# A change to a kernel

A Trainium2 kernel in raw Bass. Each change is traced through the code before it is run; then its result is given, and at the end why.

## The inputs

The reference program's inputs, by name, type and shape:

~~~text
x: float32 [4, 256, 256]
fside_BxS2xS2_0: float32 [4, 256, 256]
ctx_1024: float32 [4, 256, 128]
L0_attn_w_q: float32 [256, 256]
L0_attn_w_k: float32 [256, 256]
L0_attn_w_v: float32 [256, 256]
L0_attn_w_o: float32 [256, 256]
L0_ffn_W1: float32 [1024, 256]
L0_ffn_W2: float32 [256, 1024]
L0_ffn_W3: float32 [1024, 256]
~~~

## The kernel

This version passes the check below. Parts that the changes do not touch are left out, as marked.

~~~python
import concourse.bass as bass
from concourse import mybir
from contextlib import ExitStack
def postln_decoder_layer(
    nc: bass.Bass,
    x_rows: bass.AP,
    x_cols: bass.AP,
    w_qkv: bass.AP,
    w_o: bass.AP,
    w_gate_up: bass.AP,
    w_down: bass.AP,
    side_rows: bass.AP,
    side_cols: bass.AP,
    ctx_rows: bass.AP,
    ctx_cols: bass.AP,
    hadamard: bass.AP,
    identity: bass.AP,
    head_onehot: bass.AP,
    out: bass.AP,
):
    f32, f32r, bf16, i16 = mybir.dt.float32, mybir.dt.float32r, mybir.dt.bfloat16, mybir.dt.int16
    ALU, ACT, AX = mybir.AluOpType, mybir.ActivationFunctionType, mybir.AxisListType
    P = 128
    B, S, D = 4, 256, 256
    H, HD = 16, 16
    I = 128
    F = 1024
    KT = D // P
    TT = S // P
    FT = F // P
    NP = FT // 2
    HG = 4
    NG = H // HG
    RING = 6
    CHUNKS = 2 * B
    TERMS = 4
    NB = 6
    NROW = HD * NB
    HH = H // 2
    SH = NROW + 2 * HH
    SCALE = HD ** -0.5
    EPS, LN_EPS, QMAX = 1e-6, 1e-5, 127.0
    ROUND = 12582912.0
    ctx = ExitStack()
    with ctx:
        def sb(name, shape, dt, into=ctx):
            return into.enter_context(nc.sbuf_tensor(name, shape, dt))
        def sem(name):
            return ctx.enter_context(nc.semaphore(name))
# ... lines 50 to 70 left out
        minus_half = sb("minus_half", [P, 2], f32)
# ... lines 72 to 91 left out
        x2 = [sb(f"x2_{i}", [P, TT, D], f32) for i in range(2)]
        x2t_hi = sb("x2t_hi", [P, KT, S], f32r)
        x2t_lo = sb("x2t_lo", [P, KT, S], f32r)
        pre3 = sb("pre3", [P, TT, D], f32)
        stats3 = sb("stats3", [P, TT, 6], f32)
        meanvar3 = sb("meanvar3", [P, TT, 2], f32)
        vareps3 = sb("vareps3", [P, TT], f32)
        rstd3 = sb("rstd3", [P, TT], f32)
        y_sb = sb("y_sb", [P, TT, D], f32)
# ... lines 101 to 114 left out
        w2_hi = sb("w2_hi", [P, FT, D], f32r)
        w2_lo = sb("w2_lo", [P, FT, D], f32r)
# ... lines 117 to 122 left out
        gate = sb("gate", [P, FT, S], f32)
        hidden = sb("hidden", [P, 2, 2 * S], f32)
        hid_hi = sb("hid_hi", [P, FT, S], f32r)
        hid_lo = sb("hid_lo", [P, FT, S], f32r)
        scratch = nc.dram_tensor("qk_scratch", (CHUNKS, 2, P, NB, S), bf16, kind="Internal").ap()
        banks = [ctx.enter_context(nc.psum_tensor(f"bank{i}", [P, 512], f32)) for i in range(8)]
        score_ps, turned_ps, pv_ps, mlp_ps, ffn_ps = banks[0:2], banks[2:4], banks[4], banks[5], banks[6:8]
# ... lines 130 to 141 left out
        out_written = sem("out_written")
# ... lines 143 to 149 left out
        scores_done, max_done = sem("scores_done"), sem("max_done")
        shift_made, shift_turned, shift_read, shift_placed = (
            sem("shift_made"), sem("shift_turned"), sem("shift_read"), sem("shift_placed"))
        turned_done, exp_done = sem("turned_done"), sem("exp_done")
        pv_done, pv_read, heads_done = sem("pv_done"), sem("pv_read"), sem("heads_done")
# ... lines 155 to 163 left out
        up_done, hid_made, silu_made, act_made, act_turned = (
            sem("up_done"), sem("hid_made"), sem("silu_made"), sem("act_made"), sem("act_turned"))
        down_done, var2, rstd2, x2_done, x2_turned, x2_hi, x2_lo = (
            sem("down_done"), sem("var2"), sem("rstd2"), sem("x2_done"), sem("x2_turned"), sem("x2_hi"), sem("x2_lo"))
        w1_hi_made, w1_lo_made = sem("w1_hi_made"), sem("w1_lo_made")
        had_done, had_copied, butterfly, w2_hi_made, w2_lo_made = (
            sem("had_done"), sem("had_copied"), sem("butterfly"), sem("w2_hi_made"), sem("w2_lo_made"))
        gate_done, gate_copied, gate_silu = sem("gate_done"), sem("gate_copied"), sem("gate_silu")
        lin_done, hidden_made, hidden_hi, hidden_lo = (
            sem("lin_done"), sem("hidden_made"), sem("hidden_hi"), sem("hidden_lo"))
        ffn_done, ffn_read, var3, rstd3_made, y_done = (
            sem("ffn_done"), sem("ffn_read"), sem("var3"), sem("rstd3_made"), sem("y_done"))
        dve_step, act_step = sem("dve_step"), sem("act_step")
        block = ctx.enter_context(nc.Block())
        W_PARTS = (slice(0, D), slice(D, 2 * D), slice(2 * D, 3 * D))
        X_PARTS = (slice(0, S), slice(S, 2 * S), slice(2 * S, B * S))
        def rounds(slot):
            for h in range(H):
                slot(-1, h)
            for r in range(B + 2):
                for h in range(H):
                    slot(r, h)
            for h in range(3):
                slot(B + 2, h)
        def mlp_step(r, h):
            b, step = divmod(H * r + h - 1, H)
            return (b - 1, step) if 1 <= b <= B else (None, None)
        def ffn_step(r, h):
            return [(b, n) for b, n in ((r - 3, h + H), (r - 2, h)) if 0 <= b < B and n < H + 3]
        G_SLOTS, U_SLOTS, D_SLOTS = (2, 4, 5, 6), (8, 10, 11, 12), (14, 16)
        MERGE_SLOTS = (7, 9, 13, 17)
        def qk_bank(i):
            return banks[4 + i] if i < 4 else banks[5 + (i - 4) % 3]
        def v_bank(b):
            return banks[2 + b] if b < 2 else banks[4 + b]
        @block.sync
        def _(sp):
            xt_v = x_cols.rearrange("(k p) n -> p k n", p=P)
            for c, toks in enumerate(X_PARTS):
                sp.dma_start(xt_raw[:, :, toks], xt_v[:, :, toks]).then_inc(xt_loaded[c], 16)
            def load_side(b):
                if b >= 2:
                    sp.wait_ge(inv2, b - 1)
                sp.dma_start(side_sb[b % 2][:], side_rows[b].rearrange("(t p) d -> p t d", p=P)) \
                    .then_inc(side_loaded[b % 2], 16)
                sp.dma_start(ctx_sb[b % 2][:], ctx_rows[b].rearrange("(t p) i -> p t i", p=P)) \
                    .then_inc(side_loaded[b % 2], 16)
            def write_terms(i):
                sp.wait_ge(term2, i + 1)
                terms = qk_terms[:, i % TERMS]
                q_rows, k_rows = scratch[i, 0], scratch[i, 1]
                for dst, src in ((q_rows[:, 0:3], terms[:, 0:1, 0].broadcast_to([P, 3, S])),
                                 (q_rows[:, 3:5], terms[:, 1:2, 0].broadcast_to([P, 2, S])),
                                 (q_rows[:, 5:6], terms[:, 2:3, 0]),
                                 (k_rows[:, 0:3], terms[:, 0:3, 1]),
                                 (k_rows[:, 3:5], terms[:, 0:2, 1]),
                                 (k_rows[:, 5:6], terms[:, 0:1, 1])):
                    sp.dma_start(dst, src).then_inc(chunk_written[i], 16)
            def load_stacks(i):
                b, hf = divmod(i, 2)
                sp.wait_ge(chunk_written[i], 16 * NB)
                if b >= 2:
                    sp.wait_ge(turned_done, H * (b - 2) + HH * (hf + 1))
                for e, stack in enumerate((q_stack, k_stack)):
                    sp.dma_start(stack[b % 2][0:NROW, hf * HH:(hf + 1) * HH, :],
                                 scratch[i, e].rearrange("(h d) e n -> (d e) h n", d=HD)) \
                        .then_inc(stacks_loaded[b % 2][hf], 16)
            for i in range(4):
                write_terms(i)
                load_stacks(i)
            sp.dma_start(side_t[:], side_cols.rearrange("b (k p) o -> p (b k) o", p=P)).then_inc(cols_loaded, 16)
            sp.dma_start(ctx_t[:], ctx_cols.rearrange("b i d -> i b d")).then_inc(cols_loaded, 16)
            sp.dma_start(x_tok[:], x_rows.rearrange("(t p) d -> p t d", p=P)).then_inc(x_loaded, 16)
            sp.dma_start(wo_sb[:], w_o.rearrange("g p n -> p g n")).then_inc(wo_loaded, 16)
            load_side(0)
            load_side(1)
            for i in range(4, CHUNKS):
                write_terms(i)
            for i in range(4, CHUNKS):
                load_stacks(i)
                if i % 2:
                    load_side(i // 2)
            for b in range(B):
                sp.wait_ge(y_done, b + 1)
                sp.dma_start(out[b * S:(b + 1) * S, :].rearrange("(t p) d -> p t d", p=P), y_sb[:]) \
                    .then_inc(out_written, 16)
            sp.wait_ge(out_written, 16 * B)
        @block.gpsimd
        def _(pool):
            nc.gpsimd.memset(ones[:], 1.0)
            nc.gpsimd.memset(half[:], 0.5)
            nc.gpsimd.memset(minus_half[:], -0.5).then_inc(consts_made, 1)
            nc.gpsimd.memset(v_ext[:, :, :, HD:32], 1.0).then_inc(v_ones, 1)
            pool.wait_ge(consts_made, 1)
            def power(done, value, src, dst, exponent, made):
                pool.wait_ge(done, value)
                nc.gpsimd.tensor_tensor(dst, src, exponent, ALU.pow).then_inc(made, 1)
            pool.wait_ge(const_loaded, 32)
# ... lines 262 to 267 left out
            def split_w1(j):
                pool.wait_ge(w1_hi_made, j + 1)
                nc.gpsimd.tensor_tensor(w1_lo[:, j, :], w1_raw[:, j % 2, :], w1_hi[:, j, :].bitcast(f32),
                                        ALU.subtract).then_inc(w1_lo_made, 1)
            def butterfly_half(n):
                stage, minus = divmod(n, 2)
                src, dst = ((w2_a, w2_b), (w2_b, w2_a), (w2_a, w2_b))[stage]
                w = 1 << stage
                s = src[:].rearrange("p (g two n) d -> p g two (n d)", two=2, n=w)
                d = dst[:].rearrange("p (g two n) d -> p g two (n d)", two=2, n=w)
                if stage == 0:
                    pool.wait_ge(had_copied, NP)
                else:
                    pool.wait_ge(butterfly, 2 * stage)
                nc.gpsimd.tensor_tensor(d[:, :, minus], s[:, :, 0], s[:, :, 1],
                                        ALU.subtract if minus else ALU.add).then_inc(butterfly, 1)
            def round_part(inv, value, width, made):
                pool.wait_ge(inv, value)
                for i in range(TT):
                    last = nc.gpsimd.tensor_scalar(rounded[:, i, 0:width], scaled[:, i, 0:width], qinv[:, i:i + 1],
                                                   ROUND, ALU.mult, ALU.add)
                last.then_inc(made, 1)
            W1_SLOTS = ((0, 12), (0, 13), (1, 6), (1, 7))
            BUTTERFLY_SLOTS = ((0, 14), (0, 15), (1, 0), (1, 2), (1, 4), (1, 5))
            W2_SLOTS = ((1, 8), (1, 11))
            def slot(r, h):
                b, step = mlp_step(r, h)
                if step == 1:
                    power(var1, b + 1, vareps[:], rstd[:], minus_half[:], rstd1)
                if step == 3:
                    power(ratio1, b + 1, ratio[:], smooth[:, 1, :], half[:], root1)
                if step == 5:
                    round_part(inv1, b + 1, D, xround1)
                if step == 9:
                    power(ratio2, b + 1, ratio[:, 0:1], smooth[:, 1, 0:1], half[:, 0:1], root2)
                if step == 11:
                    round_part(inv2, b + 1, I, xround2)
                if step == 13:
                    power(var2, b + 1, vareps[:], rstd[:], minus_half[:], rstd2)
                if (r, h) in W1_SLOTS:
                    split_w1(W1_SLOTS.index((r, h)))
                if (r, h) in BUTTERFLY_SLOTS:
                    butterfly_half(BUTTERFLY_SLOTS.index((r, h)))
                if (r, h) in W2_SLOTS:
                    j = W2_SLOTS.index((r, h))
                    part = slice(j * FT // 2, (j + 1) * FT // 2)
                    pool.wait_ge(w2_hi_made, 1)
                    nc.gpsimd.tensor_tensor(w2_lo[:, part, :], w2_b[:, part, :], w2_hi[:, part, :].bitcast(f32),
                                            ALU.subtract).then_inc(w2_lo_made, 1)
                for b, n in ffn_step(r, h):
                    if n - 1 in U_SLOTS:
                        p = U_SLOTS.index(n - 1)
                        pool.wait_ge(hidden_hi, NP * b + p + 1)
                        if p == 0 and b:
                            pool.wait_ge(ffn_done, b)
                        hi = hid_hi[:, 2 * p:2 * p + 2, :].bitcast(f32).rearrange("p t n -> p (t n)")
                        nc.gpsimd.tensor_tensor(hid_lo[:, 2 * p:2 * p + 2, :].rearrange("p t n -> p (t n)"),
                                                hidden[:, p % 2, :], hi, ALU.subtract).then_inc(hidden_lo, 1)
                    if n == H + 1:
                        power(var3, b + 1, vareps3[:], rstd3[:], minus_half[:], rstd3_made)
            rounds(slot)
        @block.scalar
        def _(act):
            w_v = w_qkv.rearrange("(k p) n -> p k n", p=P)
            for i, cols in enumerate(W_PARTS):
                act.dma_start(wqkv_raw[:, :, cols], w_v[:, :, cols]).then_inc(wqkv_loaded[i], 16)
            act.dma_start(ident[:], identity).then_inc(const_loaded, 16)
            act.dma_start(onehot[NROW:SH, :], head_onehot).then_inc(const_loaded, 16)
            def w_high(i):
                act.wait_ge(wqkv_loaded[i], 16)
                nc.scalar.activation(wqkv_hi[:, :, W_PARTS[i]], wqkv_raw[:, :, W_PARTS[i]], ACT.Copy).then_inc(w_hi, 1)
            def x_high(c):
                act.wait_ge(xt_loaded[c], 16)
                nc.scalar.activation(xt_hi[:, :, X_PARTS[c]], xt_raw[:, :, X_PARTS[c]], ACT.Copy).then_inc(x_hi, 1)
            def q_term0(i):
                act.wait_ge(qk_done, i + 1)
                if i >= TERMS:
                    act.wait_ge(chunk_written[i - TERMS], 16 * NB)
                nc.scalar.activation(qk_terms[:, i % TERMS, 0].rearrange("p e n -> p (e n)"), qk_bank(i)[:],
                                     ACT.Copy).then_inc(term0, 1)
            def q_term1(i):
                act.wait_ge(rest, i + 1)
                nc.scalar.activation(qk_terms[:, i % TERMS, 1].rearrange("p e n -> p (e n)"), qk_rest[:, i % 2, :],
                                     ACT.Copy).then_inc(term1, 1)
            def copy_v(i):
                act.wait_ge(v_done, i + 1)
                if i == 0:
                    act.wait_ge(v_ones, 1)
                nc.scalar.activation(v_ext[:, 2 * i:2 * i + 2, :, 0:HD],
                                     v_bank(i)[:].rearrange("p (t h d) -> p t h d", t=2, d=HD),
                                     ACT.Copy).then_inc(v_copied, 1)
            w_high(0)
            x_high(0)
# ... lines 361 to 373 left out
            def load_w1(j):
                if j >= 2:
                    act.wait_ge(w1_lo_made, j - 1)
                act.dma_start(w1_raw[:, j % 2, :], w_gate_up[j // KT, (j % KT) * P:(j % KT + 1) * P, :]) \
                    .then_inc(w1_loaded[j % 2], 16)
            def quantise(inv, value, width, rounded_made, wrow, wcopied):
                act.wait_ge(inv, value)
                for i in range(TT, 2 * TT):
                    last = nc.scalar.activation(rounded[:, i, 0:width], scaled[:, i, 0:width], ACT.Copy,
                                                bias=ROUND, scale=qinv[:, i:i + 1])
                last.then_inc(rounded_made, 1)
                act.wait_ge(wrow, value)
                nc.scalar.activation(wscale_row[:], mlp_ps[:, 0:D], ACT.Copy).then_inc(wcopied, 1)
            def slot(r, h):
                b, step = mlp_step(r, h)
                if step == 5:
                    quantise(inv1, b + 1, D, round1, wrow1, wcopied1)
                if step == 6:
                    act.wait_ge(qturned1, b + 1)
                    nc.scalar.activation(quant_t[:].rearrange("p k n -> p (k n)"), mlp_ps[:].bitcast(bf16),
                                         ACT.Copy).then_inc(qcopied1, 1)
                if step == 11:
                    quantise(inv2, b + 1, I, round2, wrow2, wcopied2)
                if step == 12:
                    act.wait_ge(qturned2, b + 1)
                    nc.scalar.activation(quant_t[:, 0, :], mlp_ps[:, 0:256].bitcast(bf16),
                                         ACT.Copy).then_inc(qcopied2, 1)
                if step == 15:
                    act.wait_ge(x2_turned, b + 1)
                    nc.scalar.activation(x2t_hi[:].rearrange("p k n -> p (k n)"), mlp_ps[:],
                                         ACT.Copy).then_inc(x2_hi, 1)
                if 0 <= r < B:
                    g = H * r + h
# ... lines 407 to 409 left out
                    nc.scalar.activation(probs[:, g % RING, :], turned_ps[g % 2][:], ACT.Exp,
                                         scale=SCALE).then_inc(exp_done, 1)
                if r == 0:
                    if 1 <= h <= 4:
# ... lines 414 to 430 left out
                if (r, h) in ((0, 12), (0, 13), (1, 5), (1, 6)):
                    j = ((0, 12), (0, 13), (1, 5), (1, 6)).index((r, h))
                    act.wait_ge(w1_loaded[j % 2], 16 * (j // 2 + 1))
                    nc.scalar.activation(w1_hi[:, j, :], w1_raw[:, j % 2, :], ACT.Copy).then_inc(w1_hi_made, 1)
                if r == 0 and 12 <= h < 12 + NP:
                    j = h - 12
                    act.wait_ge(had_done, j + 1)
                    nc.scalar.activation(w2_a[:, 2 * j:2 * j + 2, :].rearrange("p t d -> p (t d)"),
                                         ffn_ps[j % 2][:], ACT.Copy).then_inc(had_copied, 1)
                if (r, h) == (1, 7):
                    act.wait_ge(butterfly, 6)
                    nc.scalar.activation(w2_hi[:], w2_b[:], ACT.Copy).then_inc(w2_hi_made, 1)
                if step == 7:
                    act.wait_ge(hid_made, b + 1)
                    nc.scalar.activation(silu_q[:], hid_q[:, :, 0:I], ACT.Silu).then_inc(silu_made, 1)
                for b, n in ffn_step(r, h):
                    if n in G_SLOTS:
                        p = G_SLOTS.index(n)
                        act.wait_ge(gate_done, NP * b + p + 1)
                        if p == 0 and b:
                            act.wait_ge(hidden_made, NP * b)
                        if p == 0 and b == 0:
                            act.wait_ge(butterfly, 6)
                        nc.scalar.activation(gate[:, 2 * p:2 * p + 2, :].rearrange("p t n -> p (t n)"),
                                             ffn_ps[(9 * b + p) % 2][:], ACT.Copy).then_inc(gate_copied, 1)
                    if n == 8:
                        act.wait_ge(gate_copied, NP * (b + 1))
                        nc.scalar.activation(gate[:], gate[:], ACT.Silu).then_inc(gate_silu, 1)
                    if n - 1 in U_SLOTS:
                        p = U_SLOTS.index(n - 1)
                        act.wait_ge(hidden_made, NP * b + p + 1)
                        if p == 0 and b:
                            act.wait_ge(ffn_done, b)
                        nc.scalar.activation(hid_hi[:, 2 * p:2 * p + 2, :].rearrange("p t n -> p (t n)"),
                                             hidden[:, p % 2, :], ACT.Copy).then_inc(hidden_hi, 1)
            rounds(slot)
        @block.vector
        def _(dve):
            steps = [0]
            def then(ins):
                steps[0] += 1
                ins.then_inc(dve_step, 1)
                dve.wait_ge(dve_step, steps[0])
            def w_low(i):
                cols = W_PARTS[i]
                dve.wait_ge(w_hi, i + 1)
                nc.vector.tensor_tensor(wqkv_lo[:, :, cols], wqkv_raw[:, :, cols], wqkv_hi[:, :, cols].bitcast(f32),
                                        ALU.subtract).then_inc(w_lo, 1)
            def x_low(c):
                toks = X_PARTS[c]
                dve.wait_ge(x_hi, c + 1)
                nc.vector.tensor_tensor(xt_lo[:, :, toks], xt_raw[:, :, toks], xt_hi[:, :, toks].bitcast(f32),
                                        ALU.subtract).then_inc(x_lo, 1)
            def q_rest(i):
                dve.wait_ge(term0, i + 1)
                nc.vector.tensor_tensor(qk_rest[:, i % 2, :], qk_bank(i)[:],
                                        qk_terms[:, i % TERMS, 0].rearrange("p e n -> p (e n)"),
                                        ALU.subtract).then_inc(rest, 1)
            def q_term2(i):
                dve.wait_ge(term1, i + 1)
                nc.vector.tensor_tensor(qk_terms[:, i % TERMS, 2].rearrange("p e n -> p (e n)"), qk_rest[:, i % 2, :],
                                        qk_terms[:, i % TERMS, 1].rearrange("p e n -> p (e n)"),
                                        ALU.subtract).then_inc(term2, 1)
                dve.wait_ge(term2, i + 1)
            w_low(0)
# ... lines 496 to 509 left out
            def invert_weight_maxima():
                dve.wait_ge(cols_loaded, 32)
                then(nc.vector.tensor_reduce(out=inv_side[:].rearrange("p b k -> p (b k)"), in_=side_t[:], axis=AX.X,
                                             op=ALU.max, apply_absolute_value=True))
                then(nc.vector.tensor_reduce(out=inv_ctx[:], in_=ctx_t[:], axis=AX.X, op=ALU.max,
                                             apply_absolute_value=True))
                then(nc.vector.tensor_scalar_max(inv_side[:], inv_side[:], EPS))
                then(nc.vector.tensor_scalar_max(inv_ctx[:], inv_ctx[:], EPS))
                then(nc.vector.reciprocal(inv_side[:], inv_side[:]))
                nc.vector.reciprocal(inv_ctx[:], inv_ctx[:]).then_inc(inv_made, 1)
                dve.wait_ge(inv_made, 1)
            def normalise(src, st, mv, ve, var_made):
                for t in range(TT):
                    last = nc.vector.bn_stats(st[:, t, :], src[:, t, :])
                then(last)
                for t in range(TT):
                    last = nc.vector.bn_aggr(mv[:, t, :], st[:, t, :])
                then(last)
                nc.vector.tensor_scalar_add(ve[:], mv[:, :, 1], LN_EPS).then_inc(var_made, 1)
            def apply_norm(src, mv, rs, dst, done):
                for t in range(TT):
                    last = nc.vector.tensor_scalar(dst[:, t, :], src[:, t, :], mv[:, t, 0:1], rs[:, t:t + 1],
                                                   ALU.subtract, ALU.mult)
                last.then_inc(done, 1)
            def smoothing(turned, value, width, inverse, ratio_made):
                dve.wait_ge(turned, value)
                n = width // P
                then(nc.vector.tensor_reduce(out=amax[:, 0:n], in_=mlp_ps[:, 0:n * S].rearrange("p (k n) -> p k n", k=n),
                                             axis=AX.X, op=ALU.max, apply_absolute_value=True))
                nc.vector.scalar_tensor_tensor(ratio[:, 0:n], amax[:, 0:n], EPS, inverse, ALU.max,
                                               ALU.mult).then_inc(ratio_made, 1)
            def smoothing_factors(root, value, n, made):
                dve.wait_ge(root, value)
                then(nc.vector.tensor_scalar_max(smooth[:, 1, 0:n], smooth[:, 1, 0:n], EPS))
                nc.vector.reciprocal(smooth[:, 0, 0:n], smooth[:, 1, 0:n]).then_inc(made, 1)
            def scale_both(bcast, value, rows, weights, width, scale_made, inv_made_):
                dve.wait_ge(bcast, value)
                for e, src in enumerate((rows, weights)):
                    row = mlp_ps[:, e * width:(e + 1) * width]
                    last = nc.vector.tensor_tensor(scaled[:, TT * e:TT * e + TT, 0:width], src[:],
                                                   row[:, None, :].broadcast_to([P, TT, width]), ALU.mult)
                then(last)
                then(nc.vector.tensor_reduce(out=qmax[:], in_=scaled[:, :, 0:width], axis=AX.X, op=ALU.max,
                                             apply_absolute_value=True))
                nc.vector.tensor_scalar(qscale[:], qmax[:], EPS, 1.0 / QMAX, ALU.max, ALU.mult).then_inc(scale_made, 1)
                dve.wait_ge(scale_made, value)
                nc.vector.reciprocal(qinv[:], qscale[:]).then_inc(inv_made_, 1)
            def clip(done, value, width, made):
                dve.wait_ge(done, value)
                low = rounded[:].bitcast(i16).rearrange("p t (n two) -> p t n two", two=2)[:, :, 0:width, 0]
                nc.vector.tensor_scalar(quant[:, :, 0:width], low, QMAX, -QMAX, ALU.min, ALU.max).then_inc(made, 1)
            def slot(r, h):
                mlp_early(*mlp_step(r, h))
                b = r + 1
                if 0 <= b < B:
                    g = H * b + h
                    dve.wait_ge(scores_done, g + 1)
                    nc.vector.tensor_reduce(out=rowmax[:, b % 2, :, h],
                                            in_=score_ps[g % 2][:].rearrange("p (t n) -> p t n", t=TT),
                                            axis=AX.X, op=ALU.max).then_inc(max_done, 1)
                    if h % HH == HH - 1:
                        dve.wait_ge(max_done, g + 1)
                        hf = h // HH
                        heads = rowmax[:, b % 2, :, hf * HH:(hf + 1) * HH]
# ... lines 574 to 576 left out
                        nc.vector.scalar_tensor_tensor(shift[:, hf, :, HH:2 * HH], heads, -1.0, shift[:, hf, :, 0:HH],
                                                       ALU.mult, ALU.subtract).then_inc(shift_made, 1)
                if r == 0:
                    if h < 4:
# ... lines 581 to 595 left out
            def place_shift(b, hf):
                dve.wait_ge(shift_turned, 2 * b + hf + 1)
                nc.vector.tensor_copy(shift_rows[NROW:SH, :], pv_ps[NROW:SH, S:S + P].bitcast(bf16)) \
                    .then_inc(shift_read, 1)
                dve.wait_ge(shift_read, 2 * b + hf + 1)
                if b >= 2:
                    dve.wait_ge(turned_done, H * (b - 1))
                nc.vector.tensor_copy(q_stack[b % 2][NROW:SH, hf * HH:(hf + 1) * HH, :],
                                      shift_rows[NROW:SH, None, :].broadcast_to([2 * HH, HH, S])) \
                    .then_inc(shift_placed, 1)
                dve.wait_ge(shift_placed, 2 * b + hf + 1)
            def merge_heads(g):
                b, hg = divmod(g, NG)
                dve.wait_ge(pv_done, g + 1)
                nc.vector.transpose(o_turn[:].rearrange("p c r -> p (c r)"), pv_ps[:, 0:S]).then_inc(pv_read, 1)
                dve.wait_ge(pv_read, g + 1)
                then(nc.vector.reciprocal(o_rec[:], o_turn[:, :, HD]))
                then(nc.vector.tensor_tensor(o_turn[:, :, 0:HD], o_turn[:, :, 0:HD],
                                             o_rec[:, :, None].broadcast_to([P, S // 32, HD]), ALU.mult))
                if b:
                    dve.wait_ge(proj_done, b)
                nc.vector.transpose(o_heads[:, hg, :], o_turn[:].rearrange("p c r -> p (c r)")).then_inc(heads_done, 1)
                dve.wait_ge(heads_done, g + 1)
            def mlp_early(b, step):
# ... lines 620 to 640 left out
                if step == 8:
                    dve.wait_ge(silu_made, b + 1)
                    nc.vector.tensor_tensor(act_q[:], silu_q[:], hid_q[:, :, I:2 * I], ALU.mult).then_inc(act_made, 1)
                if step == 9:
                    smoothing(act_turned, b + 1, I, inv_ctx[:, b:b + 1], ratio2)
# ... lines 646 to 655 left out
                if step == 14:
                    dve.wait_ge(rstd2, b + 1)
                    if b >= 2:
                        dve.wait_ge(ffn_read, b - 1)
                    apply_norm(pre, meanvar, rstd, x2[b % 2], x2_done)
                if step == 15:
                    dve.wait_ge(x2_hi, b + 1)
                    nc.vector.tensor_tensor(x2t_lo[:].rearrange("p k n -> p (k n)"), mlp_ps[:],
                                            x2t_hi[:].bitcast(f32).rearrange("p k n -> p (k n)"),
                                            ALU.subtract).then_inc(x2_lo, 1)
            def mlp_late(b, step):
                if step == 3:
                    smoothing_factors(root1, b + 1, KT, smooth1)
                if step == 5:
                    dve.wait_ge(xround1, b + 1)
                    clip(round1, b + 1, D, clip1)
                if step == 9:
                    smoothing_factors(root2, b + 1, 1, smooth2)
                if step == 11:
                    dve.wait_ge(xround2, b + 1)
                    clip(round2, b + 1, I, clip2)
            def ffn(b, n):
                if n - 1 in U_SLOTS:
                    p = U_SLOTS.index(n - 1)
                    dve.wait_ge(lin_done, NP * b + p + 1)
                    dve.wait_ge(gate_silu, b + 1)
                    f = NP * b + p
                    if f == 0:
                        dve.wait_ge(w2_lo_made, 2)
                    if f >= 2:
                        dve.wait_ge(hidden_lo, f - 1)
                    nc.vector.tensor_tensor(hidden[:, p % 2, :], ffn_ps[(9 * b + NP + p) % 2][:],
                                            gate[:, 2 * p:2 * p + 2, :].rearrange("p t n -> p (t n)"),
                                            ALU.mult).then_inc(hidden_made, 1)
                if n == H + 1:
                    dve.wait_ge(ffn_done, b + 1)
                    nc.vector.tensor_tensor(pre3[:], ffn_ps[(9 * b + 8) % 2][:].rearrange("p (t n) -> p t n", t=TT),
                                            x2[b % 2][:], ALU.add).then_inc(ffn_read, 1)
                    dve.wait_ge(ffn_read, b + 1)
                    normalise(pre3, stats3, meanvar3, vareps3, var3)
                if n == H + 2:
                    dve.wait_ge(rstd3_made, b + 1)
                    if b:
                        dve.wait_ge(out_written, 16 * b)
                    apply_norm(pre3, meanvar3, rstd3, y_sb, y_done)
            rounds(slot)
        @block.tensor
        def _(pe):
            def three_products(dst, pairs):
                n = 3 * len(pairs)
                i = 0
                for (w_h, w_l), (m_h, m_l) in pairs:
                    for w, m in ((w_h, m_h), (w_h, m_l), (w_l, m_h)):
                        last = nc.tensor.matmul(dst, w, m, start=(i == 0), stop=(i == n - 1))
                        i += 1
                return last
            def project_qk(i):
                b, hf = divmod(i, 2)
                pe.wait_ge(x_lo, min(b, 2) + 1)
                pe.wait_ge(w_lo, hf + 1)
                if i >= 4:
                    pe.wait_ge(rest, 4 if i < 7 else i - 2)
                for e in range(2):
                    cols, toks = slice((2 * hf + e) * P, (2 * hf + e + 1) * P), slice(b * S, (b + 1) * S)
                    last = three_products(qk_bank(i)[:, e * S:(e + 1) * S], [
                        ((wqkv_hi[:, k, cols], wqkv_lo[:, k, cols]), (xt_hi[:, k, toks], xt_lo[:, k, toks]))
                        for k in range(KT)])
                last.then_inc(qk_done, 1)
            def project_v(b):
                pe.wait_ge(w_lo, 3)
                if b >= 2:
                    pe.wait_ge(rest, 4 + b)
                for t in range(TT):
                    toks = slice((TT * b + t) * P, (TT * b + t + 1) * P)
                    last = three_products(v_bank(b)[:, t * D:(t + 1) * D], [
                        ((xt_hi[:, k, toks], xt_lo[:, k, toks]),
                         (wqkv_hi[:, k, W_PARTS[2]], wqkv_lo[:, k, W_PARTS[2]])) for k in range(KT)])
                last.then_inc(v_done, 1)
            project_qk(0)
            project_qk(1)
            project_v(0)
            project_qk(2)
            project_qk(3)
            project_v(1)
            pe.wait_ge(ident_made, 1)
            def turn_shift(b, hf):
                pe.wait_ge(shift_made, 2 * b + hf + 1)
                rows = pv_ps[NROW:SH, S:S + P].bitcast(bf16)
                for t in range(TT):
                    last = nc.tensor.transpose(rows[:, t * P:(t + 1) * P], shift[:, hf, t, :], ident_b[:])
                last.then_inc(shift_turned, 1)
            def f_bank(f):
                b, i = divmod(f, 9)
                if f >= 2:
                    lb, li = divmod(f - 2, 9)
                    if li < NP:
                        pe.wait_ge(gate_copied, NP * lb + li + 1)
                    elif li < 2 * NP:
                        pe.wait_ge(hidden_made, NP * lb + li - NP + 1)
                    else:
                        pe.wait_ge(ffn_read, lb + 1)
                return ffn_ps[f % 2]
            def inner_pair(b, w, p, f, done):
                bank = f_bank(f)
                for t in range(2):
                    cols = slice((2 * p + t) * P, (2 * p + t + 1) * P)
                    last = three_products(bank[:, t * S:(t + 1) * S], [
                        ((w1_hi[:, w * KT + k, cols], w1_lo[:, w * KT + k, cols]), (x2t_hi[:, k, :], x2t_lo[:, k, :]))
                        for k in range(KT)])
                last.then_inc(done, 1)
            def turn(dst, src, tiles, identity_tile):
                for o, (t, k) in tiles:
                    last = nc.tensor.transpose(dst[:, o:o + P], src[:, t, k * P:(k + 1) * P], identity_tile)
                return last
            def slot(r, h):
                b = r + 1
                if 0 <= b < B:
                    g = H * b + h
                    if h % HH == 0:
                        pe.wait_ge(stacks_loaded[b % 2][h // HH], 32 * (b // 2 + 1))
                    if g >= 2:
                        pe.wait_ge(max_done, g - 1)
                    for t in range(TT):
                        last = nc.tensor.matmul(score_ps[g % 2][:, t * S:(t + 1) * S],
                                                q_stack[b % 2][0:NROW, h, t * P:(t + 1) * P],
                                                k_stack[b % 2][0:NROW, h, :], start=True, stop=True)
                    last.then_inc(scores_done, 1)
                if 0 <= r < B:
# ... lines 784 to 789 left out
                    if g >= 2:
                        pe.wait_ge(exp_done, g - 1)
                    for t in range(TT):
                        last = nc.tensor.matmul(turned_ps[g % 2][:, t * S:(t + 1) * S],
# ... lines 794 to 797 left out
                if r >= 0 and h % HG == 0 and 0 <= g4 < NG * B:
                    pe.wait_ge(exp_done, HG * (g4 + 1))
                    if g4 == 2 * NG:
                        pe.wait_ge(v_copied, B)
                    if g4:
                        pe.wait_ge(pv_read, g4)
                    pe.wait_ge(shift_read, min(2 * (g4 // NG) + 2 + (g4 % NG >= 2), 2 * B))
                    for t in range(TT):
                        for j in range(HG):
# ... lines 807 to 812 left out
                if h == 2 and 0 <= r < B:
                    if r:
                        pe.wait_ge(pv_read, NG * r)
                    turn_shift(r, 1)
                if h == 10 and 0 <= r + 1 < B:
                    if r >= 0:
                        pe.wait_ge(pv_read, NG * r + 2)
                    turn_shift(r + 1, 0)
                if r == 0 and h < 4:
# ... lines 822 to 836 left out
            def spread(dst, column):
                return nc.tensor.matmul(dst, column.broadcast_to([P, P]), ident[:], start=True, stop=True)
            def mlp(b, step):
                ps = mlp_ps
                ps_b = mlp_ps[:].bitcast(bf16)
                if step == 0:
                    if b == 0:
                        pe.wait_ge(wo_loaded, 16)
                    else:
                        pe.wait_ge(x2_lo, b)
                    pe.wait_ge(heads_done, NG * (b + 1))
                    for t in range(TT):
                        for k in range(NG):
# ... lines 850 to 896 left out
                if step == 12:
                    pe.wait_ge(qcopied2, b + 1)
                    for t in range(TT):
                        last = nc.tensor.matmul(ps[:, t * D:(t + 1) * D], quant_t[:, 0, t * P:(t + 1) * P],
                                                quant_t[:, 0, S:2 * S], start=True, stop=True)
                    last.then_inc(down_done, 1)
                if step == 14:
                    pe.wait_ge(x2_done, b + 1)
                    turn(ps, x2[b % 2], [(k * S + t * P, (t, k)) for k in range(KT) for t in range(TT)],
                         ident[:]).then_inc(x2_turned, 1)
            def ffn(b, n):
                if n == G_SLOTS[0]:
                    if b == 0:
                        pe.wait_ge(had_copied, NP)
                        pe.wait_ge(w1_lo_made, 2 * KT)
                    pe.wait_ge(x2_lo, b + 1)
                if n in G_SLOTS:
                    p = G_SLOTS.index(n)
                    inner_pair(b, 0, p, 9 * b + p, gate_done)
                if n in U_SLOTS:
                    p = U_SLOTS.index(n)
                    inner_pair(b, 1, p, 9 * b + NP + p, lin_done)
                if n == D_SLOTS[0]:
                    f_bank(9 * b + 8)
                    if b == 0:
                        pe.wait_ge(w2_lo_made, 2)
                    pe.wait_ge(hidden_lo, NP * (b + 1))
                if n in D_SLOTS:
                    t = D_SLOTS.index(n)
                    toks = slice(t * P, (t + 1) * P)
                    last = three_products(ffn_ps[(9 * b + 8) % 2][:, t * D:(t + 1) * D], [
                        ((hid_hi[:, k, toks], hid_lo[:, k, toks]), (w2_hi[:, k, :], w2_lo[:, k, :]))
                        for k in range(FT)])
                    if t:
                        last.then_inc(ffn_done, 1)
            rounds(slot)
def kernel(**inputs):
    import numpy as _np
    import concourse.bacc as _bacc
    from concourse import mybir as _mybir
    from concourse.bass_utils import run_bass_kernel_spmd as _run
    a = {name: _np.ascontiguousarray(v) for name, v in inputs.items()}
    x = a["x"].reshape(1024, 256)
    side, ctx = a["fside_BxS2xS2_0"], a["ctx_1024"]
    w_o = _np.zeros((16, 32, 256), _np.float32)
    w_o[:, :16] = a["L0_attn_w_o"].T.reshape(16, 16, 256)
    had = _np.ones((1, 1), _np.float32)
    while had.shape[0] < 128:
        had = _np.block([[had, had], [had, -had]])
    onehot = _np.tile(_np.eye(8, dtype=_np.float32), (2, 2))
    arrays = {
        "x_rows": x,
        "x_cols": x.T,
        "w_qkv": _np.concatenate([a["L0_attn_w_q"].T[:, :128], a["L0_attn_w_k"].T[:, :128],
                                  a["L0_attn_w_q"].T[:, 128:], a["L0_attn_w_k"].T[:, 128:],
                                  a["L0_attn_w_v"].T], axis=1),
        "w_o": w_o.reshape(4, 128, 256),
        "w_gate_up": _np.stack([a["L0_ffn_W1"].T, a["L0_ffn_W3"].T]),
        "w_down": a["L0_ffn_W2"].T,
        "side_rows": side,
        "side_cols": side.transpose(0, 2, 1),
        "ctx_rows": ctx,
        "ctx_cols": ctx.transpose(0, 2, 1),
        "hadamard": had * _np.float32(1 / 32),
        "identity": _np.eye(128, dtype=_np.float32),
        "head_onehot": onehot,
    }
    arrays = {f"in_{n}": _np.ascontiguousarray(v) for n, v in arrays.items()}
    nc = _bacc.Bacc("TRN2", target_bir_lowering=False, num_devices=1)
    args = [nc.dram_tensor(n, v.shape, _mybir.dt.float32, kind="ExternalInput").ap() for n, v in arrays.items()]
    args.append(nc.dram_tensor("out_dram", (1024, 256), _mybir.dt.float32, kind="ExternalOutput").ap())
    postln_decoder_layer(nc, *args)
    r = _run(nc, [arrays], core_ids=[0])
    return r.results[0]["out_dram"].reshape(4, 256, 256)
~~~

## The check

Each version is built for the chip and then run in the instruction-level simulator with its race detector on. The run must end, and the outputs must be finite and agree with the reference within bounds. A version can fail by a data race, a semaphore race, a deadlock, NaN or inf, wrong values, a read of memory that it has not written, or a refusal by the build. The simulator fills memory that was never written with NaN and refuses most reads of bytes that still belong to an earlier tile.

## Change 1, to the kernel above

~~~diff
--- before.py
+++ after.py
@@ -189,8 +189,8 @@
             b, step = divmod(H * r + h - 1, H)
             return (b - 1, step) if 1 <= b <= B else (None, None)
         def ffn_step(r, h):
-            return [(b, n) for b, n in ((r - 3, h + H), (r - 2, h)) if 0 <= b < B and n < H + 3]
-        G_SLOTS, U_SLOTS, D_SLOTS = (2, 4, 5, 6), (8, 10, 11, 12), (14, 16)
+            return [(b, n) for b, n in ((r - 3, h + H), (r - 2, h)) if 0 <= b < B - 1 and n < H + 3]
+        G_SLOTS, U_SLOTS, D_SLOTS = (1, 2, 4, 5), (8, 9, 10, 11), (12, 13, 14, 15)
         MERGE_SLOTS = (7, 9, 13, 17)
         def qk_bank(i):
             return banks[4 + i] if i < 4 else banks[5 + (i - 4) % 3]
@@ -315,17 +315,18 @@
                     nc.gpsimd.tensor_tensor(w2_lo[:, part, :], w2_b[:, part, :], w2_hi[:, part, :].bitcast(f32),
                                             ALU.subtract).then_inc(w2_lo_made, 1)
                 for b, n in ffn_step(r, h):
-                    if n - 1 in U_SLOTS:
-                        p = U_SLOTS.index(n - 1)
+                    if n - 2 in U_SLOTS:
+                        p = U_SLOTS.index(n - 2)
                         pool.wait_ge(hidden_hi, NP * b + p + 1)
                         if p == 0 and b:
                             pool.wait_ge(ffn_done, b)
                         hi = hid_hi[:, 2 * p:2 * p + 2, :].bitcast(f32).rearrange("p t n -> p (t n)")
                         nc.gpsimd.tensor_tensor(hid_lo[:, 2 * p:2 * p + 2, :].rearrange("p t n -> p (t n)"),
                                                 hidden[:, p % 2, :], hi, ALU.subtract).then_inc(hidden_lo, 1)
-                    if n == H + 1:
+                    if n == H:
                         power(var3, b + 1, vareps3[:], rstd3[:], minus_half[:], rstd3_made)
             rounds(slot)
+            power(var3, B, vareps3[:], rstd3[:], minus_half[:], rstd3_made)
         @block.scalar
         def _(act):
             w_v = w_qkv.rearrange("(k p) n -> p k n", p=P)
@@ -452,18 +453,33 @@
                         if p == 0 and b == 0:
                             act.wait_ge(butterfly, 6)
                         nc.scalar.activation(gate[:, 2 * p:2 * p + 2, :].rearrange("p t n -> p (t n)"),
-                                             ffn_ps[(9 * b + p) % 2][:], ACT.Copy).then_inc(gate_copied, 1)
+                                             ffn_ps[(10 * b + p) % 2][:], ACT.Copy).then_inc(gate_copied, 1)
                     if n == 8:
                         act.wait_ge(gate_copied, NP * (b + 1))
                         nc.scalar.activation(gate[:], gate[:], ACT.Silu).then_inc(gate_silu, 1)
-                    if n - 1 in U_SLOTS:
-                        p = U_SLOTS.index(n - 1)
+                    if n - 2 in U_SLOTS:
+                        p = U_SLOTS.index(n - 2)
                         act.wait_ge(hidden_made, NP * b + p + 1)
                         if p == 0 and b:
                             act.wait_ge(ffn_done, b)
                         nc.scalar.activation(hid_hi[:, 2 * p:2 * p + 2, :].rearrange("p t n -> p (t n)"),
                                              hidden[:, p % 2, :], ACT.Copy).then_inc(hidden_hi, 1)
             rounds(slot)
+            b = B - 1
+            for p in range(NP + 1):
+                if p < NP:
+                    act.wait_ge(gate_done, NP * b + p + 1)
+                    if p == 0:
+                        act.wait_ge(hidden_made, NP * b)
+                    nc.scalar.activation(gate[:, 2 * p:2 * p + 2, :].rearrange("p t n -> p (t n)"),
+                                         banks[p][:], ACT.Silu).then_inc(gate_copied, 1)
+                if p:
+                    q = p - 1
+                    act.wait_ge(hidden_made, NP * b + q + 1)
+                    if q == 0:
+                        act.wait_ge(ffn_done, b)
+                    nc.scalar.activation(hid_hi[:, 2 * q:2 * q + 2, :].rearrange("p t n -> p (t n)"),
+                                         hidden[:, q % 2, :], ACT.Copy).then_inc(hidden_hi, 1)
         @block.vector
         def _(dve):
             steps = [0]
@@ -684,21 +700,42 @@
                         dve.wait_ge(w2_lo_made, 2)
                     if f >= 2:
                         dve.wait_ge(hidden_lo, f - 1)
-                    nc.vector.tensor_tensor(hidden[:, p % 2, :], ffn_ps[(9 * b + NP + p) % 2][:],
+                    nc.vector.tensor_tensor(hidden[:, p % 2, :], ffn_ps[(10 * b + NP + p) % 2][:],
                                             gate[:, 2 * p:2 * p + 2, :].rearrange("p t n -> p (t n)"),
                                             ALU.mult).then_inc(hidden_made, 1)
+                if n == H:
+                    add_residual(b, ffn_ps)
                 if n == H + 1:
-                    dve.wait_ge(ffn_done, b + 1)
-                    nc.vector.tensor_tensor(pre3[:], ffn_ps[(9 * b + 8) % 2][:].rearrange("p (t n) -> p t n", t=TT),
-                                            x2[b % 2][:], ALU.add).then_inc(ffn_read, 1)
-                    dve.wait_ge(ffn_read, b + 1)
-                    normalise(pre3, stats3, meanvar3, vareps3, var3)
-                if n == H + 2:
-                    dve.wait_ge(rstd3_made, b + 1)
-                    if b:
-                        dve.wait_ge(out_written, 16 * b)
-                    apply_norm(pre3, meanvar3, rstd3, y_sb, y_done)
+                    write_rows(b)
+            def add_residual(b, products):
+                dve.wait_ge(ffn_done, b + 1)
+                for t in range(TT):
+                    last = nc.vector.tensor_tensor(pre3[:, t, :], products[t][:, 0:D], x2[b % 2][:, t, :], ALU.add)
+                last.then_inc(ffn_read, 1)
+                dve.wait_ge(ffn_read, b + 1)
+                normalise(pre3, stats3, meanvar3, vareps3, var3)
+            def write_rows(b):
+                dve.wait_ge(rstd3_made, b + 1)
+                if b:
+                    dve.wait_ge(out_written, 16 * b)
+                apply_norm(pre3, meanvar3, rstd3, y_sb, y_done)
+            def last_ffn():
+                b = B - 1
+                ups = banks[4:]
+                for p in range(NP):
+                    dve.wait_ge(lin_done, NP * b + p + 1)
+                    dve.wait_ge(gate_copied, NP * b + p + 1)
+                    nc.vector.tensor_tensor(hidden[:, p % 2, :], ups[p][:],
+                                            gate[:, 2 * p:2 * p + 2, :].rearrange("p t n -> p (t n)"),
+                                            ALU.mult).then_inc(hidden_made, 1)
+                    dve.wait_ge(hidden_hi, NP * b + p + 1)
+                    hi = hid_hi[:, 2 * p:2 * p + 2, :].bitcast(f32).rearrange("p t n -> p (t n)")
+                    nc.vector.tensor_tensor(hid_lo[:, 2 * p:2 * p + 2, :].rearrange("p t n -> p (t n)"),
+                                            hidden[:, p % 2, :], hi, ALU.subtract).then_inc(hidden_lo, 1)
+                add_residual(b, banks)
+                write_rows(b)
             rounds(slot)
+            last_ffn()
         @block.tensor
         def _(pe):
             def three_products(dst, pairs):
@@ -745,9 +782,9 @@
                     last = nc.tensor.transpose(rows[:, t * P:(t + 1) * P], shift[:, hf, t, :], ident_b[:])
                 last.then_inc(shift_turned, 1)
             def f_bank(f):
-                b, i = divmod(f, 9)
+                b, i = divmod(f, 10)
                 if f >= 2:
-                    lb, li = divmod(f - 2, 9)
+                    lb, li = divmod(f - 2, 10)
                     if li < NP:
                         pe.wait_ge(gate_copied, NP * lb + li + 1)
                     elif li < 2 * NP:
@@ -756,7 +793,8 @@
                         pe.wait_ge(ffn_read, lb + 1)
                 return ffn_ps[f % 2]
             def inner_pair(b, w, p, f, done):
-                bank = f_bank(f)
+                inner_products(f_bank(f), w, p, done)
+            def inner_products(bank, w, p, done):
                 for t in range(2):
                     cols = slice((2 * p + t) * P, (2 * p + t + 1) * P)
                     last = three_products(bank[:, t * S:(t + 1) * S], [
@@ -912,24 +950,55 @@
                     pe.wait_ge(x2_lo, b + 1)
                 if n in G_SLOTS:
                     p = G_SLOTS.index(n)
-                    inner_pair(b, 0, p, 9 * b + p, gate_done)
+                    inner_pair(b, 0, p, 10 * b + p, gate_done)
                 if n in U_SLOTS:
                     p = U_SLOTS.index(n)
-                    inner_pair(b, 1, p, 9 * b + NP + p, lin_done)
-                if n == D_SLOTS[0]:
-                    f_bank(9 * b + 8)
-                    if b == 0:
-                        pe.wait_ge(w2_lo_made, 2)
-                    pe.wait_ge(hidden_lo, NP * (b + 1))
+                    inner_pair(b, 1, p, 10 * b + NP + p, lin_done)
                 if n in D_SLOTS:
-                    t = D_SLOTS.index(n)
-                    toks = slice(t * P, (t + 1) * P)
-                    last = three_products(ffn_ps[(9 * b + 8) % 2][:, t * D:(t + 1) * D], [
-                        ((hid_hi[:, k, toks], hid_lo[:, k, toks]), (w2_hi[:, k, :], w2_lo[:, k, :]))
-                        for k in range(FT)])
-                    if t:
+                    p = D_SLOTS.index(n)
+                    if p == 0:
+                        f_bank(10 * b + 8)
+                        if b == 0:
+                            pe.wait_ge(w2_lo_made, 2)
+                    if p == 1:
+                        f_bank(10 * b + 9)
+                    for q, t in (((0, 0), (1, 0)), ((0, 1), (1, 1)), ((2, 0), (2, 1)), ((3, 0), (3, 1)))[p]:
+                        pe.wait_ge(hidden_lo, NP * b + q + 1)
+                        last = down_part(q, t, ffn_ps[t])
+                    if p == NP - 1:
                         last.then_inc(ffn_done, 1)
+            def down_part(p, t, bank):
+                toks = slice(t * P, (t + 1) * P)
+                i = 0
+                for k in (2 * p, 2 * p + 1):
+                    for w, m in ((hid_hi, w2_hi), (hid_hi, w2_lo), (hid_lo, w2_hi)):
+                        last = nc.tensor.matmul(bank[:, 0:D], w[:, k, toks], m[:, k, :],
+                                                start=(p == 0 and i == 0), stop=(p == NP - 1 and i == 5))
+                        i += 1
+                return last
+            def last_ffn():
+                b = B - 1
+                gates, ups = banks[0:NP], banks[4:]
+                pe.wait_ge(x2_lo, b + 1)
+                pe.wait_ge(max_done, H * B)
+                pe.wait_ge(exp_done, H * B)
+                pe.wait_ge(pv_read, NG * B)
+                for p in range(NP + 2):
+                    if p < NP:
+                        if p == 2:
+                            pe.wait_ge(ffn_read, b)
+                        inner_products(gates[p], 0, p, gate_done)
+                        inner_products(ups[p], 1, p, lin_done)
+                    if p >= 2:
+                        q = p - 2
+                        if q == 0:
+                            pe.wait_ge(gate_copied, NP * b + TT)
+                        pe.wait_ge(hidden_lo, NP * b + q + 1)
+                        for t in range(TT):
+                            last = down_part(q, t, banks[t])
+                last.then_inc(ffn_done, 1)
             rounds(slot)
+            last_ffn()
 def kernel(**inputs):
     import numpy as _np
     import concourse.bacc as _bacc
~~~

### Trace

1. Hunks in order.
   - `ffn_step` now yields only b = 0..2. G/U/D slots become (1,2,4,5), (8,9,10,11), (12,13,14,15).
   - Pool: `hid_lo` moves to n-2 in U, `power(var3)` to n == H, and one `power(var3, B)` follows `rounds`.
   - Scalar: bank index becomes 10b+p, `hid_hi` moves to n-2, and a tail for b = 3 applies Silu to banks 0..3.
   - Vector: index 10b+NP+p; the residual is added at n = 16 from two banks, rows are written at n = 17, and a tail runs for b = 3.
   - Tensor: `f_bank` counts 10 per block, the down product is split by `down_part` into `ffn_ps[0]` and `ffn_ps[1]`, and a tail uses all eight banks.

2. Bank parity. 10b is even, so gate p uses `ffn_ps[p%2]`, up p the same (4+p), and fills 8 and 9 are `ffn_ps[0]` and `ffn_ps[1]`. The scalar and vector readers compute the same parity. `down_part(q, t, ffn_ps[t])` matches.

3. Does `f_bank` guard every reuse? f = 10b+2 waits `gate_copied` 4b+1. f = 10b+4 and +5 wait 4b+3 and 4b+4. f = 10b+6 and +7 wait `hidden_made` 4b+1 and 4b+2. f = 10b+8 waits 4b+3, whose reader used bank 6, and +9 waits 4b+4. For the next block, f = 10 and 11 give li = 8 and 9, both waiting `ffn_read` 1, which fires on the second residual add, after both banks are read. The first block's fills 0 and 1 rest on `had_copied` NP. Each bank is covered.

4. Down slots by hand, b = 0. n = 12: waits `hidden_made` 3, `w2_lo_made` 2, `hidden_lo` 1 and 2; parts (0,0), (1,0) go into bank 6. n = 13: `hidden_made` 4; parts (0,1), (1,1) into bank 7. n = 14 adds q = 2 to both, n = 15 q = 3, then `ffn_done`. `start` is true once per bank, at q = 0, i = 0. The groups stay open over slots, but in different banks. The Trainium skill's PSUM page says `first_mm` clears bits only in its own bank and quadrants, so neither loses its sum. Stray writers to banks 6 and 7 at r ≥ 2 would have to be in unseen parts; printed `qk_bank` use is early and mlp uses bank 5.

5. Can the tighter slots deadlock? Up p is issued at n = 8+p, vector multiplies at 9+p, scalar and Pool follow at 10+p. PE at n = 10 needs `hidden_made` 4b+1 (vector slot 9); at 12 it needs `hidden_lo` 4b+2 (Pool 11) and `hidden_made` 4b+3 (vector 11); at 13 `hidden_made` 4b+4 (vector 12); at 15 `hidden_lo` 4b+4 (Pool 13). Vector at 11 needs `hidden_lo` 4b+1, from Pool slot 10. All point to earlier slots. Parts of `slot`, `mlp` and `mlp_early` are left out; their own waits are unchanged.

6. G slot 1 is earlier: is `x2_lo` b+1 available? mlp step 15 of block b falls at (b+2, 0), and PE's first gate is at (b+2, 1). `ffn_read` b comes from `add_residual(b-1)` at (b+2, 0), which needs `ffn_done` b from PE at (b+1, 15). Both precede. `w1_lo_made` 4 arrives at (1, 7). The aliasing-related waits on `butterfly` 6 and `w2_lo_made` 2 remain.

7. Norm for b ≤ 2: at n = 16 vector raises `var3`, Pool's `power` in the same slot waits for it, and vector's n = 17 waits `rstd3_made`. Vector's slot (b+3, 0) needs nothing printed from Pool's later work. `out_written` 16b still guards `y_sb`. The x2 overwrite for block b waits `ffn_read` b-1, and the read of block b-2 occurred at (b+1, 0), before step 14 at (b+1, 15).

8. Tail banks. Bank 0/1 scores: `max_done` 64. Banks 2/3: `exp_done` 64. Bank 4: `pv_read` 16, while the shift columns are covered because the pv products at g4 = 14 already waited `shift_read` min(9, 8) = 8. Bank 5: `x2_lo` 4, whose vector read itself waited on scalar's `x2_hi`. Banks 6/7 are used at p = 2 and 3, after `ffn_read` 3. No bank is entered while a known reader is pending.

9. Tail down products overwrite banks 0 and 1. PE at p = 2 waits `gate_copied` 12+2 = 14, exactly the scalar reads of banks 0 and 1. Gates 2 and 3 live in banks 2 and 3. The down matmuls write only columns 0:256 and the residual reads `[:, 0:D]`.

10. Tail progress. PE issues p = 0 and 1 without a cross wait in the loop. Scalar: gate 13, gate 14, then `hid_hi` after `hidden_made` 13. Vector p = 0 waits `lin_done` 13, `gate_copied` 13, then `hidden_hi` 13, which needs `gate_done` 14, already issued. PE p = 2 issues gate 15 before waiting `hidden_lo` 13. Vector p = 1 needs `hidden_hi` 14, needing `gate_done` 15: issued. PE p = 3 issues gate 16, then waits `hidden_lo` 14; p = 4 and 5 wait 15 and 16. The chain ends with `ffn_done` 4.

11. `hidden_lo` gains a second incrementer. Could vector's 13th overlap Pool's 12th? Vector waited `ffn_done` 3 in `add_residual(2)`, and PE had waited `hidden_lo` 12 before that increment. The two are ordered, so no wait can be met ambiguously. That same `ffn_done` 3 frees `hid_lo` and both halves of `hidden` for vector.

12. Tail data. Scalar overwrites `gate` after `hidden_made` 12 and `hid_hi` after `ffn_done` 3. At p = 2 vector rewrites `hidden[:, 0]`: scalar's read ended with `hidden_hi` 13, while vector's own subtraction is covered by its wait for `hidden_hi` 14 at p = 1, which scalar raised after `hidden_made` 14, an increment on a later vector product. The subtraction sees `hidden` through `hidden_made` then `hidden_hi`, which closes the same-engine read-after-write hazard of the VectorE page. Its two SBUF inputs start in quadrant 0. Silu directly from fp32 PSUM gives the former Copy-then-Silu value. Does anything need `gate_silu` 4? No printed wait asks for it.

13. Tail norm: `var3` 4 meets Pool's appended `power`, `rstd3_made` 4 releases `write_rows(3)`, `out_written` 48 guards `y_sb`, and sync's b = 3 store waits `y_done` 4. x2[1] holds block 3 from step 14. Counts total 16 for each of `gate_done`, `lin_done`, `hidden_made`, `hidden_hi` and `hidden_lo`.

14. Weighing: no fault stands. The riskiest new access is the tail's down product into banks 0 and 1, closed by `pe.wait_ge(gate_copied, NP * b + TT)`; the shared `hidden_lo` is next, closed by `ffn_done` 3. What remains uncertain lies in the unprinted lines. The forecast is a pass.

Verdict before the run: it passes the check (chance of passing: 88 in 100).

### Result

The version passed the check.

## Why change 1 passed

A near version failed with a data race:

~~~text
PsumBankConflict: PSUM bank conflict (core 0): PE WRITE(bank7) and the earlier DVE READ(bank7) both use PSUM bank 7, partitions 0-31, and nothing orders them: the earlier instruction is DVE instruction #389 and engine PE is only synchronized with DVE instructions through #387.
Prior Instruction I-1544 : DVE TensorTensor out=[dt.float32@pre3_set+256:[[512, 128], [1, 256]]] in=[dt.float32@bank7_set:[[512, 128], [1, 256]], dt.float32@x2_0_set+256:[[512, 128], [1, 256]]] op=AluOpType.add  update:S[ffn_read]++1
[cut]
~~~

From that version to this one:

~~~diff
--- before.py
+++ after.py
@@ -722,5 +722,5 @@
             def last_ffn():
                 b = B - 1
-                ups = (banks[4], banks[5], banks[7], banks[6])
+                ups = banks[4:]
                 for p in range(NP):
                     dve.wait_ge(lin_done, NP * b + p + 1)
@@ -979,13 +979,12 @@
             def last_ffn():
                 b = B - 1
-                gates, ups = banks[0:NP], (banks[4], banks[5], banks[7], banks[6])
+                gates, ups = banks[0:NP], banks[4:]
                 pe.wait_ge(x2_lo, b + 1)
                 pe.wait_ge(max_done, H * B)
                 pe.wait_ge(exp_done, H * B)
                 pe.wait_ge(pv_read, NG * B)
-                pe.wait_ge(hidden_made, NP * b)
                 for p in range(NP + 2):
                     if p < NP:
-                        if p == NP - 1:
+                        if p == 2:
                             pe.wait_ge(ffn_read, b)
                         inner_products(gates[p], 0, p, gate_done)
~~~

The easiest place to break is where the tail of `last_ffn` takes over banks 6 and 7. `add_residual(2, ffn_ps)` reads `products[t][:, 0:D]`, so t = 0 reads bank 6 and t = 1 reads bank 7, and only the second add carries `ffn_read`. The tail's `ups = banks[4:]` puts up 2 in bank 6 and up 3 in bank 7. `if p == 2: pe.wait_ge(ffn_read, b)`, with value 3, stands before both.

The near version ordered the banks 4, 5, 7, 6 and waited at `p == NP - 1`. Up 2 therefore went to bank 7 before the wait. The message names that pair: a PE write of bank 7 against DVE #389, the add that reads `bank7_set` and carries `update:S[ffn_read]++1`.

PE was synchronized only through #387. That is likely the `x2_lo` subtraction of block 3, which precedes the two adds in the same slot. The near version's `pe.wait_ge(hidden_made, NP * b)` reached only the twelfth product, which is older than the adds. Dropping it loses nothing, since `ffn_read` 3 comes later on the same queue.

The deciding rule, that two engines must be ordered on one PSUM bank and quadrant, comes from the message and from the Trainium skill's PSUM page. The page adds that the chip raises an error instead of arbitrating. A chip run of either version: not run.

The trace in hindsight. The forecast was right. Step 8 decided it: banks 6/7 are used "at p = 2 and 3, after `ffn_read` 3", which is exactly the order the near version lacked. Step 14 ranked the down product into banks 0 and 1 as riskiest; the known failure sat at bank 7, which step 8 had already closed. Recounted: `gate_copied` 14, `hidden_lo` 12 and then 16, `shift_read` 8, `pv_read` 16, `out_written` 48. Steps 4 and 5 left the unprinted parts of `slot`, `mlp` and `mlp_early` open; the pass settles that doubt for the simulator only.

To carry over. When a tail phase reassigns PSUM banks, map each bank to its last reader in the previous phase and check that the wait on that reader's increment precedes the first write in program order. Recheck this whenever the bank order or the trip holding the wait changes.
